# A change to a kernel

A Trainium2 kernel in raw Bass. Each change is traced through the code before it is run; then its result is given, and at the end why.

## The inputs

From the reference program:

~~~python
kernel_name = 'mk_audio_tower_d2_tok_audfeat256_r4_16f496'
~~~

The reference program's inputs, by name, type and shape:

~~~text
x: float32 [64, 375, 16]
L0_tok_W: float32 [64, 256]
L0_tok_b: float32 [64]
L0_tok_gamma: float32 [64]
L0_tok_beta: float32 [64]
L0_attn_Wq: float32 [64, 64]
L0_attn_bq: float32 [64]
L0_attn_Wk: float32 [64, 64]
L0_attn_bk: float32 [64]
L0_attn_Wv: float32 [64, 64]
L0_attn_bv: float32 [64]
L0_attn_Wl: float32 [64, 64]
L0_attn_bl: float32 [64]
L0_attn_gamma: float32 [64]
L0_attn_beta: float32 [64]
L0_ffn_router_w: float32 [32, 64]
L0_ffn_router_b: float32 [32]
L0_ffn_W1: float32 [32, 64, 16]
L0_ffn_b1: float32 [32, 16]
L0_ffn_W2: float32 [32, 16, 64]
L0_ffn_b2: float32 [32, 64]
L1_attn_kw1: float32 [64, 64]
L1_attn_kb1: float32 [64]
L1_attn_kw2: float32 [32, 64]
L1_attn_kb2: float32 [32]
L1_attn_qw1: float32 [64, 64]
L1_attn_qb1: float32 [64]
L1_attn_qw2: float32 [32, 64]
L1_attn_qb2: float32 [32]
L1_attn_vw: float32 [64, 64]
L1_attn_vb: float32 [64]
L1_ffn_sW1: float32 [64, 64]
L1_ffn_sb1: float32 [64]
L1_ffn_sW2: float32 [64, 128]
L1_ffn_sb2: float32 [128]
L1_ffn_sW3: float32 [128, 64]
L1_ffn_sb3: float32 [64]
L1_ffn_eW1: float32 [4, 64, 128]
L1_ffn_eb1: float32 [4, 128]
L1_ffn_eW2: float32 [4, 128, 64]
L1_ffn_eb2: float32 [4, 64]
L1_ffn_eW3: float32 [4, 64, 64]
L1_ffn_eb3: float32 [4, 64]
L1_ffn_gW: float32 [64, 4]
L1_ffn_gb: float32 [4]
~~~

## The kernel

This version passes the check below. Parts that the changes do not touch are left out, as marked.

~~~python
from contextlib import ExitStack
import numpy as np
import concourse.bass as bass
from concourse import mybir
B, SEQ, FEAT = 64, 375, 16
PATCH, STRIDE, D = 16, 8, 64
TOK = (SEQ - PATCH) // STRIDE + 1
BLOCKS = TOK + PATCH // STRIDE - 1
P = 128
HALVES = P // D
HB = B // HALVES
CHUNKS = 4
CB = HB // CHUNKS
CW = CB * TOK
PADW = CW + D - TOK
CJ = CB // 2
TT = 60
NT = CW // (2 * TT)
NE, NH = 32, 16
MT = NE * NH // P
KP = 32
SH1, SH2, EH1, EH2, EX = 64, 128, 128, 64, 4
BANKS = 8
BIG = 2.0 ** 100
EPS = 1e-5
PI = float(np.float32(np.pi))
F32 = mybir.dt.float32
F32R = mybir.dt.float32r
BF16 = mybir.dt.bfloat16
ALU = mybir.AluOpType
ACT = mybir.ActivationFunctionType
LN_EXP = "natural_log_exp_and_others"
AX = mybir.AxisListType
PACK = [
    ("tokW", PATCH * FEAT), ("center", P), ("tokb", 1), ("tokg", 1), ("tokbeta", 1),
    ("mean", P), ("Wq", P), ("Wk", P), ("Wv", P), ("Wl", P), ("bq", 1), ("bk", 1), ("bv", 1), ("bl", 1),
    ("bng", 1), ("bnb", 1), ("avg", P), ("ident", P),
    ("router", HALVES * NE), ("routerb", HALVES * NE), ("one", D), ("rank", HALVES * NE),
    ("W1", MT * P), ("M1", HALVES * MT * P), ("W2", MT * D), ("B2", P),
    ("kw1", P), ("qw1", P), ("kw2", P), ("qw2", P), ("vw", P), ("vb", CB * D), ("causal", TOK),
    ("kb1", 1), ("qb1", 1), ("kb2", 1), ("qb2", 1), ("fold", 1), ("sbias", 1),
    ("gW", HALVES * EX), ("gb", HALVES * EX), ("grank", HALVES * EX),
    ("sW1", P), ("sW2", HALVES * P), ("sW3", D), ("eW1", EX * P), ("eW2", EX * D),
    ("eW3", 2 * D), ("eB3", P), ("gsel", HALVES * 2 * P),
    ("sb1", 1), ("sb2", 1), ("sb3", 1), ("eb1", EX), ("eb2", 2),
]
COL, WIDTH = {}, dict(PACK)
_at = 0
for _n, _w in PACK:
    COL[_n] = _at
    _at += _w
PACKW = _at
CUT1 = COL["mean"]
CUT2 = COL["router"]
HID_ACT, HID_DVE = (0, 1, 3, 5, 6), (2, 4, 7)
GT_AT, GATES_IN = 3, ((), (0, 1), (2,), (3,))
E1_ACT = ((0, 1, 3, 4, 5, 7), (0, 2, 4, 6), (0, 2, 4, 6), (0, 2, 4, 6))
BN_AFTER = 2
OH_AT = 4
AHEAD = 2
def live(c):
    return 0 <= c < CHUNKS
def psum_plan():
    plan, uses, release, count = {}, [0] * BANKS, [0] * BANKS, 0
    def fill(tile, hold=8):
        nonlocal count
        b = release.index(min(release))
        plan[tile] = (b, uses[b])
        uses[b] += 1
        release[b] = count + hold
        count += 1
    fill("setup", 1)
    for s in range(CHUNKS + 9):
        for tile, behind, hold in (("tok", 0, 12), ("var0", 1, 4), ("cen1", 2, 12), ("var1", 3, 4), ("q", 4, 4),
                                   ("k", 4, 5), ("s", 5, 7), ("v", 5, 5), ("pta", 7, 5), ("ptb", 7, 5),
                                   ("pv", 8, 5), ("wl", 9, 5)):
            if live(s - behind):
                fill((tile, s - behind), hold)
    for c in range(CHUNKS):
        if c == BN_AFTER:
            fill("bn1", 4)
        fill(("cen2", c), 12)
    for s in range(CHUNKS + 4):
        for tile, behind, hold in (("var2", 1, 3), ("lg", 4, 3)):
            if live(s - behind):
                fill((tile, s - behind), hold)
    for c in range(CHUNKS + 5):
        if live(c):
            for i in range(HALVES * MT):
                if c == 0 and i == 0:
                    fill(("oh", 0), 3)
                fill(("hid", c, i))
                if i == OH_AT and live(c + 1):
                    fill(("oh", c + 1), 5)
        if live(c - 1):
            fill(("moe", c - 1), 6)
        if live(c - 2):
# ... lines 98 to 109 left out
        for tile, behind, hold in (("st", 0, 4), ("ret", 1, 4), ("cen4", 2, 9), ("var4", 3, 3), ("s1", 4, 4)):
# ... lines 111 to 128 left out
def audio_tower_kernel(nc, xblk, wpack, out):
    plan = psum_plan()
    each = range(CHUNKS)
    with ExitStack() as ctx:
        def sb(name, *free, dt=F32):
            return ctx.enter_context(nc.sbuf_tensor(name, [P, *free], dt))
        def sem(name):
            return ctx.enter_context(nc.semaphore(name))
        bank = [ctx.enter_context(nc.psum_tensor(f"bank{i}", [P, 512], F32)) for i in range(BANKS)]
        filled = [sem(f"filled{i}") for i in range(BANKS)]
        drained = [sem(f"drained{i}") for i in range(BANKS)]
        GT = CHUNKS * NT * HALVES
        W = sb("W", PACKW)
        X = sb("X", CHUNKS, HALVES, CB, BLOCKS)
        tokW = sb("tokW_centred", 2 * D + 1)
# ... lines 144 to 151 left out
        diag = sb("diag", CHUNKS, CB, HALVES, TOK)
# ... lines 153 to 158 left out
        stats = sb("stats", CHUNKS, 6)
        bn = sb("bn", 12)
        h01 = sb("h01", CHUNKS, CW)
# ... lines 162 to 184 left out
        at, hl, x3 = z, q, x2
        xh, xl = (t[:, :, 0:CW].bitcast(F32R) for t in (e, q))
        lg = z[:, :, :].rearrange("p c n -> p (c n)")[:, 0:CHUNKS * NT * HALVES * NE].rearrange(
            "p (c g e) -> p c g e", c=CHUNKS, e=NE)
# ... lines 189 to 192 left out
        h1, h2 = (spent[:, i * CHUNKS * CW:(i + 1) * CHUNKS * CW].rearrange("p (c n) -> p c n", n=CW) for i in range(2))
        h3, x4, s1, s2, ohT, gT, res = h1, x1, z, (h0, h01), routeT, routeT, h2
        ge = pT[:, :, :, :, :].rearrange("p c b h t -> p (c b h t)").rearrange("p (u i n) -> p u i n", u=2, i=4)
        e2 = diag[:, :, :, :, :].rearrange("p c b h t -> p (c b h t)").rearrange("p (u i n) -> p u i n", u=2, i=4)
        def w(name, lo=0, n=None, rows=slice(0, P)):
            n = WIDTH[name] if n is None else n
            return W[rows, COL[name] + lo:COL[name] + lo + n]
        x_loaded = [sem(f"x_loaded{c}") for c in each]
        w_loaded = [sem(f"w_loaded{i}") for i in range(3)]
        out_stored = sem("out_stored")
        CONSTANTS = 9
        constants = sem("constants")
        sq_ready = [sem(f"sq_ready{i}") for i in range(5)]
        ln_ready = [sem(f"ln_ready{i}") for i in range(5)]
        rstd_ready = [sem(f"rstd_ready{i}") for i in range(5)]
        h0_ready, h01_ready, h1_ready = sem("h0_ready"), sem("h01_ready"), sem("h1_ready")
        max_ready, e_ready, sum_ready = sem("max_ready"), sem("e_ready"), sem("sum_ready")
        inv_ready = sem("inv_ready")
        p_ready = [sem(f"p{i}_ready") for i in range(2)]
        stats_ready, bn_step, bn_rstd, y_ready = (sem(n) for n in ("stats_ready", "bn_step", "bn_rstd", "y_ready"))
        route_step, oh_ready = sem("route_step"), sem("oh_ready")
        k_folded, q_folded, kf_ready, qf_ready = (sem(n) for n in ("k_folded", "q_folded", "kf_ready", "qf_ready"))
        weights_split, SPLITS1, SPLITS = sem("weights_split"), 7, 13
        xh_ready, xl_ready = sem("xh_ready"), sem("xl_ready")
        split_moved = [sem(f"split_moved{c}") for c in each]
        gate_step, gate_exp, gp_ready = sem("gate_step"), sem("gate_exp"), sem("gp_ready")
        def ps(tile, rows=slice(0, P), n=CW):
            return bank[plan[tile][0]][rows, 0:n]
        def claim(pe, tile):
            b, use = plan[tile]
            if use:
                pe.wait_ge(drained[b], use)
        def full(tile):
            return filled[plan[tile][0]]
        def arrived(eng, tile):
            b, use = plan[tile]
            eng.wait_ge(filled[b], use + 1)
        def free(tile):
            return drained[plan[tile][0]]
        def evacuated(eng, tile):
            b, use = plan[tile]
            eng.wait_ge(drained[b], use + 1)
        half = [slice(D * h, D * h + D) for h in range(HALVES)]
        block = ctx.enter_context(nc.Block())
        @block.sync
        def _(sp):
            sp.dma_start(W[:, 0:CUT1], wpack[:, 0:CUT1]).then_inc(w_loaded[0], 16)
            sp.dma_start(W[:, CUT1:CUT2], wpack[:, CUT1:CUT2]).then_inc(w_loaded[1], 16)
            for c in range(1, CHUNKS):
                sp.dma_start(X[:, c], xblk[:, c]).then_inc(x_loaded[c], 16)
            sp.dma_start(W[:, CUT2:PACKW], wpack[:, CUT2:PACKW]).then_inc(w_loaded[2], 16)
            for r in range(2):
                for c in each:
                    n = CHUNKS * r + c
# ... lines 247 to 258 left out
        def _(pe):
            mm = nc.tensor.matmul
            def centre(i, src, c):
                t = (f"cen{i}", c)
                claim(pe, t)
                mm(ps(t), w("center"), src[:, c, 0:CW], start=True, stop=True).then_inc(full(t), 1)
            def variance(i, c):
                pe.wait_ge(sq_ready[i], c + 1)
                t = (f"var{i}", c)
                claim(pe, t)
                mm(ps(t), w("mean"), sq[:, c, :], start=True, stop=True).then_inc(full(t), 1)
            def values(t, x, weight):
                claim(pe, t)
                c = t[1]
                for b in range(CB):
                    j, s = b // 2, b % 2
                    last = mm(bank[plan[t][0]][half[s], j * P:j * P + P], x[:, c, b * TOK:b * TOK + D],
                              w(weight), start=True, stop=True)
                last.then_inc(full(t), 1)
            def products(t, stationary, diagonal):
                claim(pe, t)
                c = t[1]
                for b in range(CB):
                    j, s = b // 2, b % 2
                    last = mm(bank[plan[t][0]][half[s], 2 * j * TOK:2 * (j + 1) * TOK],
                              stationary[:, c, b * TOK:b * TOK + D], diagonal[:, c, b, :, :], start=True, stop=True)
                last.then_inc(full(t), 1)
            def weighted_values(t, pairs):
                claim(pe, t)
                c = t[1]
                for j in range(CJ):
                    for h in range(HALVES):
                        last = mm(bank[plan[t][0]][half[h], 2 * j * TOK:2 * (j + 1) * TOK],
                                  v[:, c, j, h, :], pairs[:, c, HALVES * j + h, :, :], start=True, stop=True)
                last.then_inc(full(t), 1)
            pe.wait_ge(w_loaded[0], 16)
            for i in range(2):
                mm(bank[0][:, i * D:i * D + D], w("tokW", i * P, P, half[0]), w("center", 0, D, half[0]),
                   start=True, stop=True)
            mm(bank[0][:, 2 * D:2 * D + 1], w("center"), w("tokb"), start=True, stop=True).then_inc(full("setup"), 1)
            evacuated(pe, "setup")
            for s in range(CHUNKS + 9):
                if live(s):
                    pe.wait_ge(x_loaded[s], 16)
                    claim(pe, ("tok", s))
                    for i in range(2):
                        for h in range(HALVES):
                            last = mm(ps(("tok", s), half[h]), tokW[:, i * D:i * D + D], X[:, s, h, :, i:i + TOK],
                                      start=(i == 0), stop=(i == 1))
                    last.then_inc(full(("tok", s)), 1)
                if live(s - 1):
                    pe.wait_ge(w_loaded[1], 16)
                    variance(0, s - 1)
                if live(s - 2):
                    pe.wait_ge(h0_ready, s - 1)
                    centre(1, h0, s - 2)
                if live(s - 3):
                    variance(1, s - 3)
                if live(s - 4):
# ... lines 318 to 320 left out
                    for n, wn in (("q", "Wq"), ("k", "Wk")):
                        claim(pe, (n, c))
                        mm(ps((n, c)), w(wn), x1[:, c, 0:CW], start=True, stop=True).then_inc(full((n, c)), 1)
                if live(s - 5):
                    c = s - 5
                    pe.wait_ge(constants, CONSTANTS)
                    evacuated(pe, ("q", c))
                    evacuated(pe, ("k", c))
                    products(("s", c), q, diag)
                    values(("v", c), x1, "Wv")
                if live(s - 7):
# ... lines 332 to 334 left out
                    for j, n in enumerate(("pta", "ptb")):
                        claim(pe, (n, c))
                        for i in range(4):
                            g = 4 * j + i
                            last = nc.tensor.transpose(bank[plan[(n, c)][0]][:, i * P:i * P + P],
                                                       twice[:, c, g].rearrange("p i m -> p (i m)"), w("ident"))
                        last.then_inc(full((n, c)), 1)
                if live(s - 8):
                    c = s - 8
                    for n in ("v", "pta", "ptb"):
                        evacuated(pe, (n, c))
                    weighted_values(("pv", c), pT)
                if live(s - 9):
                    c = s - 9
                    evacuated(pe, ("pv", c))
                    claim(pe, ("wl", c))
                    mm(ps(("wl", c)), w("Wl"), at[:, c, :], start=True, stop=True).then_inc(full(("wl", c)), 1)
            for c in each:
                if c == BN_AFTER:
                    pe.wait_ge(bn_step, 1)
                    claim(pe, "bn1")
                    mm(ps("bn1", n=2), w("avg"), bn[:, 0:2], start=True, stop=True).then_inc(full("bn1"), 1)
                pe.wait_ge(h01_ready, c + 1)
                claim(pe, ("cen2", c))
                mm(ps(("cen2", c)), w("center"), h01[:, c, :], start=True, stop=False)
            for s in range(CHUNKS + 4):
                if live(s):
                    pe.wait_ge(y_ready, s + 1)
                    mm(ps(("cen2", s)), w("center"), hl[:, s, 0:CW], start=False, stop=True).then_inc(full(("cen2", s)), 1)
                if live(s - 1):
                    variance(2, s - 1)
                if live(s - 4):
                    t, c = ("lg", s - 4), s - 4
                    pe.wait_ge(w_loaded[2], 16)
                    evacuated(pe, ("cen2", c))
                    claim(pe, t)
                    for r in range(2):
                        mm(ps(t, half[r], NT * HALVES * NE).rearrange("p (u g) -> p u g", u=NT), w("one"),
                           w("routerb").rearrange("p (o g) -> p o g", o=1).broadcast_to([P, NT, HALVES * NE]),
                           start=True, stop=False)
                    for i in range(2 * NT):
                        u, r = i // 2, i % 2
                        last = mm(bank[plan[t][0]][half[r], u * HALVES * NE:(u + 1) * HALVES * NE],
                                  x2[:, c, i * TT:i * TT + D], w("router"), start=False, stop=(i >= 2 * NT - 2))
                    last.then_inc(full(t), 1)
            def one_hot_rows(c):
                t = ("oh", c)
                pe.wait_ge(oh_ready, c + 1)
                claim(pe, t)
                for u in range(NT):
                    for r in range(2):
                        last = mm(bank[plan[t][0]][half[r], 2 * u * TT:2 * (u + 1) * TT], onehot[:, c % 2, u, :],
                                  ident_b[:, :].rearrange("p (s t) -> p s t", s=2)[:, :, 0:TT], start=True, stop=True)
                last.then_inc(full(t), 1)
            def hidden(c, i):
                t = ("hid", c, i)
                claim(pe, t)
                for r in range(2):
                    mm(ps(t), w1s[:, r, i % MT, :], xs[:, i // MT, c, :], start=(r == 0), stop=False)
            def hidden_own(c, i):
                t = ("hid", c, i)
                mm(ps(t), m1s[:, i, :], ohT[:, c, :], start=False, stop=True).then_inc(full(t), 1)
            for c in range(CHUNKS + 5):
                if live(c):
# ... lines 399 to 411 left out
                if live(c - 1):
# ... lines 413 to 415 left out
                    for m in range(MT):
                        for h in range(HALVES):
                            evacuated(pe, ("hid", c - 1, h * MT + m))
                            last = mm(ps(t, half[h]), w("W2", m * D, D), hid[:, (c - 1) % 2, h * MT + m, :],
                               start=False, stop=(m == MT - 1))
                    last.then_inc(full(t), 1)
                if live(c - 2):
                    evacuated(pe, ("moe", c - 2))
# ... lines 424 to 474 left out
            for c in range(CHUNKS + 1):
# ... lines 476 to 494 left out
                if c:
                    evacuated(pe, ("gt", c - 1))
                    for i in range(4):
# ... lines 498 to 500 left out
                        for j in range(2):
                            x = 2 * pair + j
                            evacuated(pe, ("e1", c - 1, h * EX + x))
                            last = mm(ps(t, half[j]), w("eW2", x * D, D), hid[:, (c - 1) % 2, h * EX + x, :],
                                      start=True, stop=True)
                        last.then_inc(full(t), 1)
                        t = ("g", c - 1, i)
                        claim(pe, t)
                        mm(ps(t), gsel[:, i, :], gT[:, c - 1, :], start=True, stop=True).then_inc(full(t), 1)
                    t = ("fin", c - 1)
                    claim(pe, t)
# ... lines 512 to 516 left out
                    for pair in range(2):
                        for h in range(HALVES):
                            evacuated(pe, ("g", c - 1, 2 * h + pair))
                            last = mm(ps(t, half[h]), w("eW3", pair * D, D), ge[:, (c - 1) % 2, 2 * h + pair, :],
                                      start=False, stop=(pair == 1))
                    last.then_inc(full(t), 1)
        @block.scalar
        def _(act):
            f = nc.scalar.activation
            def square(i, tile, c, bias=0.0):
                arrived(act, (tile, c))
                f(sq[:, c, :], ps((tile, c)), ACT.Square, bias=bias).then_inc(sq_ready[i], 1)
            def log_variance(i, c):
                t = (f"var{i}", c)
                arrived(act, t)
                f(lnv[:, c, :], ps(t), ACT.Ln, bias=eps[:, 0:1]).then_inc(free(t), 1)
            def deviation(i, c):
                evacuated(act, (f"var{i}", c))
                f(rstd[:, c, :], lnv[:, c, :], ACT.Exp, scale=-0.5).then_inc(rstd_ready[i], 1)
            def split_hi(x, tile, c):
                evacuated(act, (tile, c))
                f(xh[:, c, :], x[:, c, 0:CW], ACT.Copy).then_inc(xh_ready, 1)
            act.dma_start(X[:, 0], xblk[:, 0]).then_inc(x_loaded[0], 16)
            act.preload_act_table_set(LN_EXP)
            act.wait_ge(constants, 1)
            evacuated(act, "setup")
            for s in range(CHUNKS + 9):
# ... lines 544 to 548 left out
                    deviation(0, s - 1)
                if live(s - 2):
                    square(1, "cen1", s - 2)
                if live(s - 3):
                    log_variance(1, s - 3)
                if live(s - 3):
                    deviation(1, s - 3)
                if live(s - 4):
                    c = s - 4
                    act.wait_ge(w_loaded[1], 16)
                    arrived(act, ("q", c))
                    f(q[:, c, 0:CW], ps(("q", c)), ACT.Identity, bias=w("bq")).then_inc(free(("q", c)), 1)
                if live(s - 5):
                    c = s - 5
                    evacuated(act, ("s", c))
                    f(e[:, c, 0:CW], e[:, c, 0:CW], ACT.Exp, scale=1.0 / D).then_inc(e_ready, 1)
                    arrived(act, ("v", c))
                    f(v[:, c].rearrange("p j h d -> p (j h d)"), ps(("v", c), n=CB * D), ACT.Copy)\
                        .then_inc(free(("v", c)), 1)
                if live(s - 7):
                    c = s - 7
                    arrived(act, ("pta", c))
                    for r in range(2):
                        rows = slice(D * r, D * r + TOK)
                        last = f(pT[rows, c, 0:4, r, :],
                                 bank[plan[("pta", c)][0]][rows, :].rearrange("p (g s n) -> p g s n", s=2, n=D)[:, :, r, 0:TOK],
                                 ACT.Copy)
                    last.then_inc(free(("pta", c)), 1)
                if live(s - 9):
                    c = s - 9
                    arrived(act, ("wl", c))
                    f(hl[:, c, 0:CW], ps(("wl", c)), ACT.Identity, bias=w("bl")).then_inc(free(("wl", c)), 1)
            act.wait_ge(bn_step, 4)
            f(bn[:, 5:6], bank[plan["bn1"][0]][:, 1:2], ACT.Ln, bias=bn[:, 4:5]).then_inc(free("bn1"), 1)
            evacuated(act, "bn1")
            f(bn[:, 6:7], bn[:, 5:6], ACT.Exp, scale=-0.5).then_inc(bn_rstd, 1)
            act.wait_ge(bn_step, 6)
            act.wait_ge(stats_ready, CHUNKS)
            for c in each:
                f(hl[:, c, 0:CW], hl[:, c, 0:CW], ACT.Relu, bias=bn[:, 8:9], scale=bn[:, 7:8]).then_inc(y_ready, 1)
            for s in range(CHUNKS + 4):
                if live(s):
                    square(2, "cen2", s)
                if live(s - 1):
                    log_variance(2, s - 1)
                    deviation(2, s - 1)
                if live(s - 3):
                    split_hi(x2, "cen2", s - 3)
                if live(s - 4):
                    c = s - 4
                    arrived(act, ("lg", c))
                    f(lg[:, c].rearrange("p g e -> p (g e)"), ps(("lg", c), n=NT * HALVES * NE), ACT.Copy)\
                        .then_inc(free(("lg", c)), 1)
            def route_rows(c):
                t = ("oh", c)
                arrived(act, t)
                f(ohT[:, c, :], ps(t), ACT.Copy).then_inc(free(t), 1)
# ... lines 606 to 622 left out
            for c in each:
                for n, dst in (("k1", k1), ("q1", q1)):
                    arrived(act, (n, c))
                    f(dst[:, c, 0:CW], ps((n, c)), ACT.Tanh, bias=w(n[0] + "b1")).then_inc(free((n, c)), 1)
            for c in each:
                for n, dst in (("k2", kf), ("q2", qf)):
                    arrived(act, (n, c))
                    f(dst[:, c, 0:CW], ps((n, c)), ACT.Tanh, bias=w(n[0] + "b2")).then_inc(free((n, c)), 1)
            act.preload_act_table(ACT.Sin)
            for c in each:
                act.wait_ge(k_folded, c + 1)
                f(kf[:, c, 0:CW], kf[:, c, 0:CW], ACT.Sin, bias=w("sbias"), scale=PI).then_inc(kf_ready, 1)
                act.wait_ge(q_folded, c + 1)
                for h in range(HALVES):
# ... lines 637 to 679 left out
        def _(pool):
# ... lines 681 to 700 left out
            def split_lo(x, c, count):
                pool.wait_ge(xh_ready, count)
                pool.tensor_tensor(xl[:, c, :], x[:, c, 0:CW], xh[:, c, :], ALU.subtract).then_inc(xl_ready, 1)
            for name, dst in (("W1", w1s), ("M1", m1s[:, :, :].rearrange("p i m -> p (i m)")), ("B2", b2s[:, :]),
                              ("ident", ident_r), ("gsel", gsel), ("eW1", e1s), ("eB3", b3s)):
# ... lines 706 to 721 left out
                else:
# ... lines 723 to 726 left out
                    pool.wait_ge(weights_split, n)
                    pool.tensor_tensor(lo, src, hi, ALU.subtract).then_inc(weights_split, 1)
                    n += 1
                pool.wait_ge(weights_split, n)
# ... lines 731 to 734 left out
        def _(dve):
            tt, ts, stt = nc.vector.tensor_tensor, nc.vector.tensor_scalar, nc.vector.scalar_tensor_tensor
            def across(column, n):
                return column.rearrange("p (g o) -> p g o", o=1).broadcast_to([column.shape[0], column.shape[1], n])
            def normalise(i, dst, c):
                dve.wait_ge(rstd_ready[i], c + 1)
                t = (f"cen{i}", c)
                tt(dst[:, c, 0:CW], ps(t), rstd[:, c, :], ALU.mult).then_inc(free(t), 1)
            arrived(dve, "setup")
            nc.vector.tensor_copy(tokW[:, :], bank[0][:, 0:2 * D + 1]).then_inc(free("setup"), 1)
            evacuated(dve, "setup")
            for s in range(CHUNKS + 10):
                if live(s - 1):
                    c = s - 1
                    dve.wait_ge(rstd_ready[0], c + 1)
                    t = ("tok", c)
                    stt(out=z[:, c, :], in0=ps(t), scalar=tokW[:, 2 * D:2 * D + 1], in1=rstd[:, c, :],
                        op0=ALU.add, op1=ALU.mult).then_inc(free(t), 1)
                    evacuated(dve, t)
                    ts(h0[:, c, :], z[:, c, :], w("tokg"), w("tokbeta"), ALU.mult, ALU.add).then_inc(h0_ready, 1)
                if live(s - 3):
                    normalise(1, x1, s - 3)
                if live(s - 4):
                    c = s - 4
                    dve.wait_ge(w_loaded[1], 16)
                    dve.wait_ge(constants, CONSTANTS)
                    arrived(dve, ("k", c))
                    for h in range(HALVES):
                        last = ts(diag[half[h], c, :, h, :], ps(("k", c), half[h]).rearrange("p (b t) -> p b t", t=TOK),
                                  w("bk", rows=half[h]), None, ALU.add)
                    last.then_inc(free(("k", c)), 1)
                if live(s - 5):
                    c = s - 5
                    arrived(dve, ("s", c))
                    scores = ps(("s", c)).rearrange("p (b m) -> p b m", b=CB)
                    nc.vector.reduce_max(mx[:, c, :], scores, AX.X).then_inc(max_ready, 1)
                    dve.wait_ge(max_ready, c + 1)
                    tt(e[:, c, 0:CW].rearrange("p (b m) -> p b m", b=CB), scores, across(mx[:, c, :], TOK),
                       ALU.subtract).then_inc(free(("s", c)), 1)
                if live(s - 6):
                    c = s - 6
                    ec = e[:, c, 0:CW].rearrange("p (b m) -> p b m", b=CB)
                    dve.wait_ge(e_ready, c + 1)
                    nc.vector.reduce_sum(rsum[:, c, :], ec, AX.X).then_inc(sum_ready, 1)
                    dve.wait_ge(sum_ready, c + 1)
                    nc.vector.reciprocal(rinv[:, c, :], rsum[:, c, :]).then_inc(inv_ready, 1)
                    dve.wait_ge(inv_ready, c + 1)
                    tt(twice[:, c, :, 0, 0:TOK], ec, across(rinv[:, c, :], TOK), ALU.mult).then_inc(p_ready[0], 1)
                if live(s - 7):
                    c = s - 7
                    arrived(dve, ("ptb", c))
                    for r in range(2):
                        rows = slice(D * r, D * r + TOK)
                        last = nc.vector.tensor_copy(
                            pT[rows, c, 4:8, r, :],
                            bank[plan[("ptb", c)][0]][rows, :].rearrange("p (g s n) -> p g s n", s=2, n=D)[:, :, r, 0:TOK])
                    last.then_inc(free(("ptb", c)), 1)
                if live(s - 8):
                    c = s - 8
                    arrived(dve, ("pv", c))
                    ts(at[:, c, :], ps(("pv", c)), w("bv"), None, ALU.add).then_inc(free(("pv", c)), 1)
                if live(s - 9):
                    c = s - 9
                    evacuated(dve, ("wl", c))
                    nc.vector.bn_stats(stats[:, c, :], hl[:, c, 0:CW]).then_inc(stats_ready, 1)
            dve.wait_ge(stats_ready, CHUNKS)
            nc.vector.bn_aggr(bn[:, 0:2], stats[:, :, :]).then_inc(bn_step, 1)
            arrived(dve, "bn1")
            mean = bank[plan["bn1"][0]][:, 0:1]
            tt(bn[:, 3:4], bn[:, 0:1], mean, ALU.subtract).then_inc(bn_step, 1)
            ts(bn[:, 2:3], mean, -1.0, None, ALU.mult).then_inc(bn_step, 1)
            dve.wait_ge(bn_step, 2)
            stt(out=bn[:, 4:5], in0=bn[:, 3:4], scalar=bn[:, 3:4], in1=eps[:, 0:1], op0=ALU.mult, op1=ALU.add)\
                .then_inc(bn_step, 1)
            dve.wait_ge(bn_rstd, 1)
            tt(bn[:, 7:8], bn[:, 6:7], w("bng"), ALU.mult).then_inc(bn_step, 1)
            dve.wait_ge(bn_step, 5)
            stt(out=bn[:, 8:9], in0=bn[:, 2:3], scalar=bn[:, 7:8], in1=w("bnb"), op0=ALU.mult, op1=ALU.add)\
                .then_inc(bn_step, 1)
            for c in each:
                dve.wait_ge(y_ready, c + 1)
                dve.wait_ge(h01_ready, c + 1)
                tt(h1[:, c, :], h01[:, c, :], hl[:, c, 0:CW], ALU.add).then_inc(h1_ready, 1)
            for c in each:
                normalise(2, x2, c)
            def route(c):
                n = c * 4
                b = c % 2
                evacuated(dve, ("lg", c))
                nc.vector.reduce_max(lmx[:, b, :], lg[:, c], AX.X).then_inc(route_step, 1)
                dve.wait_ge(route_step, n + 1)
                tt(first[:, b], lg[:, c], across(lmx[:, b, :], NE), ALU.is_equal).then_inc(route_step, 1)
                dve.wait_ge(route_step, n + 2)
                by_tile = first[:, b].rearrange("p (u h) e -> p u (h e)", u=NT)
                tt(by_tile, by_tile, w("rank").rearrange("p (o g) -> p o g", o=1).broadcast_to([P, NT, HALVES * NE]),
                   ALU.mult).then_inc(route_step, 1)
                dve.wait_ge(route_step, n + 3)
                nc.vector.reduce_max(lmx[:, b, :], first[:, b], AX.X).then_inc(route_step, 1)
                dve.wait_ge(route_step, n + 4)
                if c >= 2:
# ... lines 835 to 839 left out
            for c in range(CHUNKS + 4):
                if live(c):
                    if c >= 2:
                        arrived(dve, ("moe", c - 2))
                    for i in HID_DVE:
                        t = ("hid", c, i)
                        arrived(dve, t)
                        ts(hid[:, c % 2, i, :], ps(t), 0.0, None, ALU.max).then_inc(free(t), 1)
                    if live(c + 2):
                        route(c + 2)
                if live(c - 1):
                    t = ("moe", c - 1)
                    arrived(dve, t)
                    stt(out=h2[:, c - 1, :], in0=ps(t), scalar=0.0, in1=h1[:, c - 1, :],
                        op0=ALU.max, op1=ALU.add).then_inc(free(t), 1)
                if live(c - 3):
                    normalise(3, x3, c - 3)
            def layer1_values(c):
                t = ("v3", c)
                arrived(dve, t)
                tt(v[:, c].rearrange("p j h d -> p (j h d)"), ps(t, n=CB * D), w("vb"), ALU.add).then_inc(free(t), 1)
            layer1_values(0)
            for c in each:
                for n, folded, dst in (("k2", k_folded, kf), ("q2", q_folded, qf)):
                    evacuated(dve, (n, c))
                    stt(out=dst[:, c, 0:CW], in0=dst[:, c, 0:CW], scalar=w("fold"), in1=dst[:, c, 0:CW],
                        op0=ALU.mult, op1=ALU.min).then_inc(folded, 1)
            for c in range(1, CHUNKS):
                layer1_values(c)
# ... lines 869 to 885 left out
            G = slice(0, P)
# ... lines 887 to 917 left out
            dve.wait_ge(gate_step, 13)
            tt(gc[G], gc[G], rank, ALU.mult).then_inc(gate_step, 1)
            dve.wait_ge(gate_step, 14)
            nc.vector.reduce_max(gs[G, 3, :], gc[G], AX.X).then_inc(gate_step, 1)
            dve.wait_ge(gate_step, 15)
            tt(gm2[G], gc[G], across(gs[G, 3, :], EX), ALU.is_equal).then_inc(gate_step, 1)
            tt(gs[G, 4, :], gs[G, 1, :], gs[G, 0, :], ALU.subtract).then_inc(gate_step, 1)
            dve.wait_ge(gate_exp, 2)
            ts(gs[G, 6, :], gs[G, 5, :], 1.0, None, ALU.add).then_inc(gate_step, 1)
            dve.wait_ge(gate_step, 18)
            nc.vector.reciprocal(gs[G, 2, :], gs[G, 6, :]).then_inc(gate_step, 1)
            dve.wait_ge(gate_step, 19)
            tt(gs[G, 7, :], gs[G, 5, :], gs[G, 2, :], ALU.mult).then_inc(gate_step, 1)
            tt(gm1[G], gm1[G], across(gs[G, 2, :], EX), ALU.mult).then_inc(gate_step, 1)
            dve.wait_ge(gate_step, 20)
            tt(gm2[G], gm2[G], across(gs[G, 7, :], EX), ALU.mult).then_inc(gate_step, 1)
            dve.wait_ge(gate_step, 22)
            tt(gsum[G], gm1[G], gm2[G], ALU.add).then_inc(gate_step, 1)
            dve.wait_ge(gate_step, 23)
            gates = gsum[:, :, :].rearrange("p (t h) e -> p t (h e)", h=HALVES)
            hi, lo = (gp[:, :, :, i * HALVES * EX:(i + 1) * HALVES * EX].rearrange("p c u g -> p (c u) g") for i in range(2))
            nc.vector.tensor_copy(hi, gates).then_inc(gate_step, 1)
            dve.wait_ge(gate_step, 24)
            tt(lo, gates, hi, ALU.subtract).then_inc(gp_ready, 1)
            for c in range(CHUNKS + 1):
                if c < CHUNKS:
                    if c >= 2:
                        arrived(dve, ("e2", c - 2, 3))
                    for i in range(HALVES * EX):
# ... lines 947 to 951 left out
                        if i == 5 and c:
                            t = ("gt", c)
                            arrived(dve, t)
                            nc.vector.tensor_copy(gT[:, c, :], ps(t)).then_inc(free(t), 1)
                if c:
                    for i in range(4):
                        t = ("g", c - 1, i)
                        arrived(dve, t)
                        evacuated(dve, ("e2", c - 1, i))
                        tt(ge[:, (c - 1) % 2, i, :], ps(t), e2[:, (c - 1) % 2, i, :], ALU.mult).then_inc(free(t), 1)
                    t = ("fin", c - 1)
                    arrived(dve, t)
                    stt(out=res[:, c - 1, :], in0=ps(t), scalar=w("sb3"), in1=h3[:, c - 1, :],
                        op0=ALU.add, op1=ALU.add).then_inc(free(t), 1)
def pack_weights(a):
    pack = np.zeros((P, PACKW), np.float32)
    def put(name, block, row=0, lo=0):
        pack[row:row + block.shape[0], COL[name] + lo:COL[name] + lo + block.shape[1]] = block
    def both(name, block):
        for h in range(HALVES):
            put(name, block, D * h, block.shape[1] * h)
    def column(name, vec, lo=0):
        for r in range(0, P, len(vec)):
            put(name, vec[:, None], r, lo)
    eye = np.eye(D, dtype=np.float32)
    ones = np.ones((D, D), np.float32)
    put("tokW", a["L0_tok_W"])
    both("center", eye - np.float32(1.0 / D) * ones)
    both("mean", np.float32(1.0 / D) * ones)
    column("tokb", a["L0_tok_b"])
    column("tokg", a["L0_tok_gamma"])
    column("tokbeta", a["L0_tok_beta"])
    for n in "qkvl":
        both("W" + n, a["L0_attn_W" + n])
        column("b" + n, a["L0_attn_b" + n])
    column("bng", a["L0_attn_gamma"])
    column("bnb", a["L0_attn_beta"])
    pack[:, COL["avg"]:COL["avg"] + P] = np.tile(np.float32(0.5) * eye, (2, 2))
    put("ident", np.eye(P, dtype=np.float32))
    both("router", a["L0_ffn_router_w"].T)
    put("routerb", np.tile(a["L0_ffn_router_b"], (P, HALVES)))
    put("one", np.ones((1, D), np.float32))
    put("rank", np.tile(np.arange(NE, 0, -1, dtype=np.float32), (P, HALVES)))
# ... lines 995 to 1005 left out
    for n in "kq":
        both(n + "w1", a[f"L1_attn_{n}w1"].T)
        both(n + "w2", np.tile(a[f"L1_attn_{n}w2"].T, (1, 2)))
# ... lines 1009 to 1011 left out
    put("vb", np.tile(a["L1_attn_vb"], (P, CB)))
# ... lines 1013 to 1018 left out
    put("gb", np.tile(a["L1_ffn_gb"], (P, HALVES)))
    put("grank", np.tile(np.arange(EX, 0, -1, dtype=np.float32), (P, HALVES)))
# ... lines 1021 to 1040 left out
def kernel(**inputs):
# ... lines 1042 to 1047 left out
    args = [nc.dram_tensor(n, v.shape, F32, kind="ExternalInput").ap() for n, v in arrays.items()]
    out = nc.dram_tensor("out", (P, CHUNKS, CW), F32, kind="ExternalOutput").ap()
# ... lines 1050 to 1054 left out
~~~

## The check

Each version is built for the chip and then run in the instruction-level simulator with its race detector on. The run must end, and the outputs must be finite and agree with the reference within bounds. A version can fail by a data race, a semaphore race, a deadlock, NaN or inf, wrong values, a read of memory that it has not written, or a refusal by the build. The simulator fills memory that was never written with NaN and refuses most reads of bytes that still belong to an earlier tile.

## Change 1, to the kernel above

~~~diff
--- before.py
+++ after.py
@@ -32,7 +32,7 @@
 LN_EXP = "natural_log_exp_and_others"
 AX = mybir.AxisListType
 PACK = [
-    ("tokW", PATCH * FEAT), ("center", P), ("tokb", 1), ("tokg", 1), ("tokbeta", 1),
+    ("tokW", P), ("center", P), ("tokb", 1), ("tokg", 1), ("tokbeta", 1),
     ("mean", P), ("Wq", P), ("Wk", P), ("Wv", P), ("Wl", P), ("bq", 1), ("bk", 1), ("bv", 1), ("bl", 1),
     ("bng", 1), ("bnb", 1), ("avg", P), ("ident", P),
     ("router", HALVES * NE), ("routerb", HALVES * NE), ("one", D), ("rank", HALVES * NE),
@@ -55,18 +55,22 @@
 HID_ACT, HID_DVE = (0, 1, 3, 5, 6), (2, 4, 7)
 GT_AT, GATES_IN = 3, ((), (0, 1), (2,), (3,))
 E1_ACT = ((0, 1, 3, 4, 5, 7), (0, 2, 4, 6), (0, 2, 4, 6), (0, 2, 4, 6))
-BN_AFTER = 2
+RELU_ACT = 2
+BN_AFTER = 1
 OH_AT = 4
 AHEAD = 2
 def live(c):
     return 0 <= c < CHUNKS
 def psum_plan():
-    plan, uses, release, count = {}, [0] * BANKS, [0] * BANKS, 0
+    plan, uses, drains, release, count = {}, [0] * BANKS, [0] * BANKS, [0] * BANKS, 0
+    readers = {"k": 2}
     def fill(tile, hold=8):
         nonlocal count
         b = release.index(min(release))
-        plan[tile] = (b, uses[b])
+        after = drains[b] + readers.get(tile[0], 1)
+        plan[tile] = (b, uses[b], drains[b], after)
         uses[b] += 1
+        drains[b] = after
         release[b] = count + hold
         count += 1
     fill("setup", 1)
@@ -76,13 +80,13 @@
                                    ("pv", 8, 5), ("wl", 9, 5)):
             if live(s - behind):
                 fill((tile, s - behind), hold)
-    for c in range(CHUNKS):
+    for c in range(RELU_ACT):
         if c == BN_AFTER:
             fill("bn1", 4)
         fill(("cen2", c), 12)
     for s in range(CHUNKS + 4):
-        for tile, behind, hold in (("var2", 1, 3), ("lg", 4, 3)):
-            if live(s - behind):
+        for tile, behind, hold in (("cen2", 0, 10), ("var2", 1, 3), ("lg", 4, 3)):
+            if live(s - behind) and not (tile == "cen2" and s < RELU_ACT):
                 fill((tile, s - behind), hold)
     for c in range(CHUNKS + 5):
         if live(c):
@@ -205,7 +209,7 @@
         sq_ready = [sem(f"sq_ready{i}") for i in range(5)]
         ln_ready = [sem(f"ln_ready{i}") for i in range(5)]
         rstd_ready = [sem(f"rstd_ready{i}") for i in range(5)]
-        h0_ready, h01_ready, h1_ready = sem("h0_ready"), sem("h01_ready"), sem("h1_ready")
+        y_step, h0_ready, h01_ready, h1_ready = sem("y_step"), sem("h0_ready"), sem("h01_ready"), sem("h1_ready")
         max_ready, e_ready, sum_ready = sem("max_ready"), sem("e_ready"), sem("sum_ready")
         inv_ready = sem("inv_ready")
         p_ready = [sem(f"p{i}_ready") for i in range(2)]
@@ -219,19 +223,19 @@
         def ps(tile, rows=slice(0, P), n=CW):
             return bank[plan[tile][0]][rows, 0:n]
         def claim(pe, tile):
-            b, use = plan[tile]
+            b, use, before, _ = plan[tile]
             if use:
-                pe.wait_ge(drained[b], use)
+                pe.wait_ge(drained[b], before)
         def full(tile):
             return filled[plan[tile][0]]
         def arrived(eng, tile):
-            b, use = plan[tile]
+            b, use, _, _ = plan[tile]
             eng.wait_ge(filled[b], use + 1)
         def free(tile):
             return drained[plan[tile][0]]
         def evacuated(eng, tile):
-            b, use = plan[tile]
-            eng.wait_ge(drained[b], use + 1)
+            b, _, _, after = plan[tile]
+            eng.wait_ge(drained[b], after)
         half = [slice(D * h, D * h + D) for h in range(HALVES)]
         block = ctx.enter_context(nc.Block())
         @block.sync
@@ -292,9 +296,7 @@
                                   v[:, c, j, h, :], pairs[:, c, HALVES * j + h, :, :], start=True, stop=True)
                 last.then_inc(full(t), 1)
             pe.wait_ge(w_loaded[0], 16)
-            for i in range(2):
-                mm(bank[0][:, i * D:i * D + D], w("tokW", i * P, P, half[0]), w("center", 0, D, half[0]),
-                   start=True, stop=True)
+            mm(bank[0][:, 0:2 * D], w("tokW"), w("center"), start=True, stop=True)
             mm(bank[0][:, 2 * D:2 * D + 1], w("center"), w("tokb"), start=True, stop=True).then_inc(full("setup"), 1)
             evacuated(pe, "setup")
             for s in range(CHUNKS + 9):
@@ -349,7 +351,7 @@
                     evacuated(pe, ("pv", c))
                     claim(pe, ("wl", c))
                     mm(ps(("wl", c)), w("Wl"), at[:, c, :], start=True, stop=True).then_inc(full(("wl", c)), 1)
-            for c in each:
+            for c in range(RELU_ACT):
                 if c == BN_AFTER:
                     pe.wait_ge(bn_step, 1)
                     claim(pe, "bn1")
@@ -359,8 +361,13 @@
                 mm(ps(("cen2", c)), w("center"), h01[:, c, :], start=True, stop=False)
             for s in range(CHUNKS + 4):
                 if live(s):
-                    pe.wait_ge(y_ready, s + 1)
-                    mm(ps(("cen2", s)), w("center"), hl[:, s, 0:CW], start=False, stop=True).then_inc(full(("cen2", s)), 1)
+                    if s < RELU_ACT:
+                        pe.wait_ge(y_ready, s + 1)
+                        mm(ps(("cen2", s)), w("center"), hl[:, s, 0:CW], start=False, stop=True)\
+                            .then_inc(full(("cen2", s)), 1)
+                    else:
+                        pe.wait_ge(h1_ready, s - RELU_ACT + 1)
+                        centre(2, h1, s)
                 if live(s - 1):
                     variance(2, s - 1)
                 if live(s - 4):
@@ -558,6 +565,10 @@
                     act.wait_ge(w_loaded[1], 16)
                     arrived(act, ("q", c))
                     f(q[:, c, 0:CW], ps(("q", c)), ACT.Identity, bias=w("bq")).then_inc(free(("q", c)), 1)
+                    act.wait_ge(constants, CONSTANTS)
+                    arrived(act, ("k", c))
+                    f(diag[half[1], c, :, 1, :], ps(("k", c), half[1]).rearrange("p (b t) -> p b t", t=TOK),
+                      ACT.Identity, bias=w("bk", rows=half[1])).then_inc(free(("k", c)), 1)
                 if live(s - 5):
                     c = s - 5
                     evacuated(act, ("s", c))
@@ -576,15 +587,14 @@
                     last.then_inc(free(("pta", c)), 1)
                 if live(s - 9):
                     c = s - 9
-                    arrived(act, ("wl", c))
+                    act.wait_ge(stats_ready, c + 1)
                     f(hl[:, c, 0:CW], ps(("wl", c)), ACT.Identity, bias=w("bl")).then_inc(free(("wl", c)), 1)
             act.wait_ge(bn_step, 4)
             f(bn[:, 5:6], bank[plan["bn1"][0]][:, 1:2], ACT.Ln, bias=bn[:, 4:5]).then_inc(free("bn1"), 1)
             evacuated(act, "bn1")
             f(bn[:, 6:7], bn[:, 5:6], ACT.Exp, scale=-0.5).then_inc(bn_rstd, 1)
             act.wait_ge(bn_step, 6)
-            act.wait_ge(stats_ready, CHUNKS)
-            for c in each:
+            for c in range(RELU_ACT):
                 f(hl[:, c, 0:CW], hl[:, c, 0:CW], ACT.Relu, bias=bn[:, 8:9], scale=bn[:, 7:8]).then_inc(y_ready, 1)
             for s in range(CHUNKS + 4):
                 if live(s):
@@ -759,10 +769,8 @@
                     dve.wait_ge(w_loaded[1], 16)
                     dve.wait_ge(constants, CONSTANTS)
                     arrived(dve, ("k", c))
-                    for h in range(HALVES):
-                        last = ts(diag[half[h], c, :, h, :], ps(("k", c), half[h]).rearrange("p (b t) -> p b t", t=TOK),
-                                  w("bk", rows=half[h]), None, ALU.add)
-                    last.then_inc(free(("k", c)), 1)
+                    ts(diag[half[0], c, :, 0, :], ps(("k", c), half[0]).rearrange("p (b t) -> p b t", t=TOK),
+                       w("bk", rows=half[0]), None, ALU.add).then_inc(free(("k", c)), 1)
                 if live(s - 5):
                     c = s - 5
                     arrived(dve, ("s", c))
@@ -795,14 +803,14 @@
                     ts(at[:, c, :], ps(("pv", c)), w("bv"), None, ALU.add).then_inc(free(("pv", c)), 1)
                 if live(s - 9):
                     c = s - 9
-                    evacuated(dve, ("wl", c))
-                    nc.vector.bn_stats(stats[:, c, :], hl[:, c, 0:CW]).then_inc(stats_ready, 1)
+                    arrived(dve, ("wl", c))
+                    nc.vector.bn_stats(stats[:, c, :], ps(("wl", c))).then_inc(stats_ready, 1)
             dve.wait_ge(stats_ready, CHUNKS)
             nc.vector.bn_aggr(bn[:, 0:2], stats[:, :, :]).then_inc(bn_step, 1)
             arrived(dve, "bn1")
             mean = bank[plan["bn1"][0]][:, 0:1]
             tt(bn[:, 3:4], bn[:, 0:1], mean, ALU.subtract).then_inc(bn_step, 1)
-            ts(bn[:, 2:3], mean, -1.0, None, ALU.mult).then_inc(bn_step, 1)
+            stt(out=bn[:, 2:3], in0=mean, scalar=-1.0, in1=w("bl"), op0=ALU.mult, op1=ALU.subtract).then_inc(bn_step, 1)
             dve.wait_ge(bn_step, 2)
             stt(out=bn[:, 4:5], in0=bn[:, 3:4], scalar=bn[:, 3:4], in1=eps[:, 0:1], op0=ALU.mult, op1=ALU.add)\
                 .then_inc(bn_step, 1)
@@ -811,7 +819,16 @@
             dve.wait_ge(bn_step, 5)
             stt(out=bn[:, 8:9], in0=bn[:, 2:3], scalar=bn[:, 7:8], in1=w("bnb"), op0=ALU.mult, op1=ALU.add)\
                 .then_inc(bn_step, 1)
-            for c in each:
+            dve.wait_ge(bn_step, 6)
+            for c in range(RELU_ACT, CHUNKS):
+                evacuated(dve, ("wl", c))
+                ts(hl[:, c, 0:CW], hl[:, c, 0:CW], bn[:, 7:8], bn[:, 8:9], ALU.mult, ALU.add).then_inc(y_step, 1)
+            for c in range(RELU_ACT, CHUNKS):
+                dve.wait_ge(y_step, c - RELU_ACT + 1)
+                dve.wait_ge(h01_ready, c + 1)
+                stt(out=h1[:, c, :], in0=hl[:, c, 0:CW], scalar=0.0, in1=h01[:, c, :], op0=ALU.max, op1=ALU.add)\
+                    .then_inc(h1_ready, 1)
+            for c in range(RELU_ACT):
                 dve.wait_ge(y_ready, c + 1)
                 dve.wait_ge(h01_ready, c + 1)
                 tt(h1[:, c, :], h01[:, c, :], hl[:, c, 0:CW], ALU.add).then_inc(h1_ready, 1)
@@ -975,7 +992,8 @@
             put(name, vec[:, None], r, lo)
     eye = np.eye(D, dtype=np.float32)
     ones = np.ones((D, D), np.float32)
-    put("tokW", a["L0_tok_W"])
+    for i in range(2):
+        put("tokW", a["L0_tok_W"][:, i * P:i * P + P], D * i)
     both("center", eye - np.float32(1.0 / D) * ones)
     both("mean", np.float32(1.0 / D) * ones)
     column("tokb", a["L0_tok_b"])
~~~

### Trace

Step 1. The hunks in order.
- PACK: `tokW` shrinks from 256 to 128 columns, so every later `COL` moves by 128.
- Constants: `RELU_ACT = 2`, `BN_AFTER = 1`.
- `psum_plan`: plan entries become (bank, use, drains before, drains after); `k` counts two drains; `cen2` 2 and 3 move into the s loop, with `bn1` between `cen2` 0 and 1.
- Semaphore `y_step` is new; `claim` and `evacuated` use drain counts.
- PE: setup in one matmul; `cen2` 0 and 1 stay accumulated, 2 and 3 use `centre(2, h1, s)`.
- ACT: writes the second half of `diag`; waits `stats_ready` before `hl`; Relu for two chunks only.
- DVE: first half of `diag`; `bn_stats` from PSUM; `bn[:, 2:3]` includes `bl`; scale and shift plus `h1` for chunks 2 and 3.
- Host: `tokW` stacked in two row halves.

Step 2. Setup matmul. `mm(bank[0][:, 0:2 * D], w("tokW"), w("center"))` has K = 128, M = 128, N = 128. Rows 0-63 of `tokW` hold source columns 0-127, and rows 64-127 hold columns 128-255. `both("center", ...)` puts a block at (0,0) and one at (64,64), zeros elsewhere. Output columns 0-63 therefore contract rows 0-63 only, and columns 64-127 rows 64-127, which are the former i = 0 and i = 1 products. Could the following matmul at column 128 harm them, being start=True in the same bank? The Trainium skill's PSUM page says such a matmul clears bits, not data, and nothing accumulates later in those columns. All three operands lie before `CUT1`, under `w_loaded[0]`. 256 = 2·P, so all rows are filled. The values agree.

Step 3. Drain counting. `fill` sets `after = drains[b] + readers.get(tile[0], 1)`. For the strings "setup" and "bn1", `tile[0]` is 's' or 'b', so 1; only tuple tiles named "k" get 2 ("k1", "k2" do not match). `setup`: before 0, after 1. For a `k` tile with before n, after is n+2; the next claim of that bank waits n+2, so both the ACT and the DVE increment are needed. Does any wait ask for n+1, which either could meet? `claim` uses `before` and `evacuated` uses `after`; neither can be n+1 in that bank. The semaphore is sound. The rest of `psum_plan` is partly left out; the printed users index `plan[t][0]` or unpack four.

Step 4. The `k` split. ACT reads partitions 64-127 of the bank and writes `diag[half[1], c, :, 1, :]`; DVE reads partitions 0-63 and writes `diag[half[0], c, :, 0, :]`. Is it a PSUM collision? The two ranges are quadrants 2-3 and 0-1 of one bank, and the skill's PSUM page states that different quadrants run clean. Shapes are [64, 8, 45] on both sides; bias `bk` starts at partition 64 as the data does. The background of `diag` is guarded on ACT by `act.wait_ge(constants, CONSTANTS)`, and `bk` by `w_loaded[1]`. PE reads `diag` after `evacuated(pe, ("k", c))`, which now needs both writers.

Step 5. Can ACT hang at `arrived(act, ("k", c))`? PE issues q then k at the same s. The claim of k may need an earlier tile drained by ACT; v and pta tiles from s-1 were drained in ACT's turn s-1. A `cen1` tile at s-1 drains at s by DVE, but its hold is 12 and k comes at most about ten fills later; at c = 0, `cen1` 1 precedes k 0 by six fills. `tok` of s-1 drains after ACT's `deviation(0, s-1)`, before q in the same turn. No cycle. The pool lines that raise `constants` are left out; DVE already waits for them at the same s.

Step 6. The `wl` path. PE fills wl c; DVE `arrived`, `bn_stats(stats[:, c, :], ps(("wl", c)))` of 360 elements, increments `stats_ready`; ACT waits `stats_ready` c+1, reads the same bank, writes `hl`, increments the drain. The two readers are serial, so no same-quadrant overlap. `stats_ready` rises on DVE only, 1 to 4 in order. The drain comes after both reads. ACT's turn s = 9 needs DVE's turn s = 9, whose ACT inputs (`e_ready` for chunk 3) come from ACT's s = 8. No cycle.

Step 7. Statistics. `bl` no longer enters the statistics: the variance is unchanged, and `bn[:, 3:4]` is a difference of means, so the bias, equal in both halves, cancels. `stt` gives (mean · -1) - bl, the negated true mean. It takes one PSUM and one SBUF tensor. Increment counts stay: aggr 1, tt 2, stt 3, stt 4, then 5 and 6. ACT reads the `bn1` bank at `bn_step` 4, after both DVE reads of it.

Step 8. ACT's removed `act.wait_ge(stats_ready, CHUNKS)`. Is Relu reading `hl` chunks 0 and 1 before ACT's own Identity has landed? Between them stands `evacuated(act, "bn1")`, met by ACT's own later Ln increment. The PSUM page says ScalarE queues are strict FIFO and engine-attached updates fire at completion, so that increment lies behind the Identity writes. In addition, `bn_step` 4 covers chunk 0: PE claims `cen2` 0 before the `bn1` matmul. Closed.

Step 9. DVE on chunks 2 and 3. `dve.wait_ge(bn_step, 6)` covers `bn[:, 7:8]` and `bn[:, 8:9]`; `evacuated(dve, ("wl", c))` covers ACT's write of `hl`. ACT's Relu stops at chunk 1, so the in-place `ts` has no rival. `y_step` reaches 1, 2 and is awaited as 1, 2. Then `h1` = max(y, 0) + h01, with `h01_ready` 3 and 4. `h1_ready` becomes 1 for chunk 2, 2 for chunk 3, then 3 and 4 for chunks 0 and 1. PE waits s-2+1: 1 at s = 2 and 2 at s = 3. Match. The storage `spent` behind `h1` is defined in left-out lines; at this point all stage-one PE work is behind `stats_ready` 4.

Step 10. Plan order against PE order. With t the count at `cen2` 0: cen2_0 t, bn1 t+1, cen2_1 t+2, var2_0 t+3 (s = 1), cen2_2 t+4, var2_1 t+5, cen2_3 t+6, var2_2 t+7, var2_3 t+8, lg0 t+9 through lg3 t+12. PE issues the same sequence. The previous eight fills (wl0, pta3, ptb3, pv2, wl1, pv3, wl2, wl3) all hold 5, so cen2_0 takes wl0's bank, bn1 pta3's, cen2_2 wl1's, cen2_3 wl2's, var2_2 wl3's. var2_3 then takes bn1's bank, and the lg tiles take var2 banks. No claim waits on an undrained `cen2`. lg c waits `evacuated("cen2", c)`, after DVE's normalise.

Step 11. Deadlock round bn. PE waits `bn_step` 1 before cen2_1; DVE reaches `bn_aggr` after four stats, with no need of cen2. DVE does chunks 2 and 3 first and needs no ACT Relu. ACT's `square(2, "cen2", 2)` needs PE, which needs `h1_ready` 1, already obtainable. Each wait has a source ahead of it.

Step 12. Overwrites of `hl`: `xl` aliases `q`, written by Pool after `xh_ready`, itself after normalise drained `cen2` c; DVE issues that after every `h1` instruction. PE's reads of `hl` 0 and 1 precede the cen2 fill. Ordered.

Step 13. No fault is found in the printed lines. The riskiest new access is ACT's and DVE's shared reading of the `k` bank with two drains, closed by disjoint quadrants and `evacuated` waiting on `after`. Residual doubt lies in left-out users of `spent`, `h1_ready` and `y_ready`. The forecast is a pass.

Verdict before the run: it passes the check (chance of passing: 87 in 100).

### Result

The version passed the check.

## Why change 1 passed

A near version failed with a data race:

~~~text
PsumBankConflict: PSUM bank conflict (core 0): Activation READ(bank6) and the earlier DVE READ(bank6) both use PSUM bank 6, partitions 0-31, and nothing orders them: the earlier instruction is DVE instruction #46 and engine Activation is only synchronized with DVE instructions through #39.
Prior Instruction I-1893 : DVE BNStats wait:S[filled6]>=5 out=[dt.float32@stats_set:[[24, 128], [1, 6]]] in=[dt.float32@bank6_set:[[512, 128], [1, 360]]]  update:S[drained6]++1
[cut]
~~~

From that version to this one:

~~~diff
--- before.py
+++ after.py
@@ -64,5 +64,5 @@
 def psum_plan():
     plan, uses, drains, release, count = {}, [0] * BANKS, [0] * BANKS, [0] * BANKS, 0
-    readers = {"k": 2, "wl": 2}
+    readers = {"k": 2}
     def fill(tile, hold=8):
         nonlocal count
@@ -214,5 +214,5 @@
         inv_ready = sem("inv_ready")
         p_ready = [sem(f"p{i}_ready") for i in range(2)]
-        bn_step, bn_rstd, y_ready = (sem(n) for n in ("bn_step", "bn_rstd", "y_ready"))
+        stats_ready, bn_step, bn_rstd, y_ready = (sem(n) for n in ("stats_ready", "bn_step", "bn_rstd", "y_ready"))
         route_step, oh_ready = sem("route_step"), sem("oh_ready")
         k_folded, q_folded, kf_ready, qf_ready = (sem(n) for n in ("k_folded", "q_folded", "kf_ready", "qf_ready"))
@@ -588,5 +588,5 @@
                 if live(s - 9):
                     c = s - 9
-                    arrived(act, ("wl", c))
+                    act.wait_ge(stats_ready, c + 1)
                     f(hl[:, c, 0:CW], ps(("wl", c)), ACT.Identity, bias=w("bl")).then_inc(free(("wl", c)), 1)
             act.wait_ge(bn_step, 4)
@@ -805,7 +805,6 @@
                     c = s - 9
                     arrived(dve, ("wl", c))
-                    nc.vector.bn_stats(stats[:, c, :], ps(("wl", c))).then_inc(free(("wl", c)), 1)
-            for c in each:
-                evacuated(dve, ("wl", c))
+                    nc.vector.bn_stats(stats[:, c, :], ps(("wl", c))).then_inc(stats_ready, 1)
+            dve.wait_ge(stats_ready, CHUNKS)
             nc.vector.bn_aggr(bn[:, 0:2], stats[:, :, :]).then_inc(bn_step, 1)
             arrived(dve, "bn1")
@@ -823,4 +822,5 @@
             dve.wait_ge(bn_step, 6)
             for c in range(RELU_ACT, CHUNKS):
+                evacuated(dve, ("wl", c))
                 ts(hl[:, c, 0:CW], hl[:, c, 0:CW], bn[:, 7:8], bn[:, 8:9], ALU.mult, ALU.add).then_inc(y_step, 1)
             for c in range(RELU_ACT, CHUNKS):
~~~

The place most easily broken is the PSUM bank of each `wl` tile. DVE now takes its statistics from it, `nc.vector.bn_stats(stats[:, c, :], ps(("wl", c)))`, and ACT reads the same bank and partitions for `hl`. The line that keeps them apart is `act.wait_ge(stats_ready, c + 1)`. Only `bn_stats` raises that semaphore, in chunk order, so ACT's read starts after DVE's has completed. ACT alone then increments the drain, so one drain per `wl` tile is the right count.

The near version had `arrived(act, ("wl", c))` instead. Both engines could start on the fill, and the two drain increments protected the next claim and DVE's `evacuated` waits before `bn_aggr`, not one read from the other. Its message reports this: the earlier instruction is I-1893, a DVE BNStats waiting `S[filled6]>=5`, reading 360 elements of bank 6 and updating `drained6`; Activation was synchronized only through DVE #39, not #46. The Activation instruction is not named; it is likely the Identity that writes `hl`.

The deciding rule is in the message, and the Trainium skill's PSUM page agrees: two engines in one bank and 32-partition quadrant collide, reads against reads included. By that page's account of the chip, the near version would raise an error and mostly read wrong data there if the two reads overlapped in time (not run).

The two readers of the `k` bank need no such wait: they use partitions 0-63 and 64-127, which are different quadrants.

The trace in hindsight. The forecast was right. Step 6 decided it: it put `stats_ready` between the two readers of the `wl` bank and counted one drain after both, which is the difference from the near version. The bank sequence of step 10 recounts correctly, from `wl` 0's bank for `cen2` 0 to the `var2` banks for the `lg` tiles. Step 13 ranked the `k` bank as riskiest; the near run points to `wl` instead.

Steps 5, 9 and 12 touched left-out lines: the Pool increments of `constants`, the definition of `spent`, and the users of `xl`. Step 8 infers completion order from strict FIFO. The pass settles these for the simulator only, not for a chip.

To carry over. When a change gives a PSUM tile a second reader on another engine, check that a semaphore orders the two reads or that they use different quadrants; a drain count of two guards only what waits for the full count, such as the next fill.
